# A change to a kernel

A Trainium2 kernel in raw Bass. Each change is traced through the code before it is run; then its result is given, and at the end why.

## The inputs

The reference program's inputs, by name, type and shape:

~~~text
x: float32 [1250, 1024]
src: int32 [40000]
dst: int32 [40000]
L0_gnn_W: float32 [1024, 1024]
L0_gnn_b: float32 [1024]
L0_ffn_Wq: float32 [16, 1024, 64]
L0_ffn_Wk: float32 [16, 1024, 64]
L0_ffn_Wv: float32 [16, 8, 1024, 64]
L0_ffn_Wo: float32 [16, 8, 64, 1024]
L0_ffn_Wsel_v: float32 [16, 8, 1024]
L0_ffn_Wsel_o: float32 [16, 8, 1024]
L0_ffn_ln1_g: float32 [1024]
L0_ffn_ln1_b: float32 [1024]
L0_ffn_ln2_g: float32 [1024]
L0_ffn_ln2_b: float32 [1024]
L0_ffn_W1: float32 [1024, 512]
L0_ffn_b1: float32 [512]
L0_ffn_W2: float32 [512, 1024]
L0_ffn_b2: float32 [1024]
~~~

## The kernel

This version passes the check below. Parts that the changes do not touch are left out, as marked.

~~~python
from contextlib import ExitStack
import concourse.bass as bass
from concourse import mybir
ALU = mybir.AluOpType
ACT = mybir.ActivationFunctionType
AX_X = mybir.AxisListType.X
F32 = mybir.dt.float32
F16 = mybir.dt.float16
I32 = mybir.dt.int32
ds = bass.ds
N = 1250
D = 1024
E_EDGES = 40000
H, P, EX, F = 16, 64, 8, 512
NROT = 32
EPS = 1e-5
T = 125
NT = N // T
PITCH = 128
# ... lines 20 to 24 left out
HALF = D // 2
GROUPS = ((0, 4), (4, 4), (8, 2))
SX = 64.0
SW = 256.0
SQ = 16.0
# ... lines 30 to 32 left out
PAIRS = EX // 2
CH = 2
NCK = NT // CH
KU = NT // 2
SPLIT = 3
CHN = CH * T
# ... lines 39 to 52 left out
        self.engine, self.sem, self.base, self.n = engine, sem, 0, 0
# ... lines 54 to 68 left out
def build(nc, x, src, dst, dst_rows, wg, bg, wsel, wqkv, wo, w1, b1, w2, rowvecs, ctab, gtab, rtab, out):
# ... lines 70 to 74 left out
    with ctx:
        ps = ctx.enter_context(nc.psum_tensor("ps", [128, 8, 512], F32))
# ... lines 77 to 89 left out
        acc = arena[0:T, :].rearrange("p (t d) -> p t d", t=NT)
# ... lines 91 to 133 left out
        wo_hi = sb("wo_hi", [128, PAIRS, D], F16, att)
        wo_lo = sb("wo_lo", [128, PAIRS, D], F16, att)
        stage = sb("stage", [128, 2, D], F32, att)
        tok = sb("tok", [T, NT, TOKW], F16, att)
        vt = sb("vt", [T, NT, 2 * P + 2], F16, att)
# ... lines 139 to 142 left out
        qkT = sb("qkT", [128, 2, NT, PITCH], F16, att)
        qb = sb("qb", [P + 1, NT, PITCH], F16, att)
        kb = sb("kb", [P + 1, NT, PITCH], F16, att)
        mx = sb("mx", [T, 2], F32, att)
        pT_hi = sb("pT_hi", [T, 2, NT, CH, PITCH], F16, att)
        pT_lo = sb("pT_lo", [T, 2, NT, CH, PITCH], F16, att)
        p32 = sb("p32", [T, 2, 2 * CHN], F32, att)
        go_b = sb("go_b", [128, 2, PAIRS, CHN], F32, att)
        og32 = sb("og32", [128, PAIRS, CHN], F32, att)
        og_hi = sb("og_hi", [128, 2, PAIRS, CH, PITCH], F16, att)
        og_lo = sb("og_lo", [128, 2, PAIRS, CH, PITCH], F16, att)
        rsum = sb("rsum", [T, CH], F32, att)
        o_part = sb("o_part", [T, CH, P], F32, att)
# ... lines 156 to 220 left out
        att_pads = sem("att_pads")
        proj_ready = sem("proj_ready")
        qk_pass = sem("qk_pass")
        rope_ready = sem("rope_ready")
        v32_ready = sem("v32_ready")
# ... lines 226 to 234 left out
        qm_turned = sem("qm_turned")
        qb_ready = sem("qb_ready")
# ... lines 237 to 239 left out
        av_ready = sem("av_ready")
        rs_ready = sem("rs_ready")
        opart_ready = sem("opart_ready")
        o32_ready = sem("o32_ready")
        ot_ready = sem("ot_ready")
        og_ready = sem("og_ready")
        og_hi_ready = sem("og_hi_ready")
        og_pair_ready = sem("og_pair_ready")
        go_in0 = sem("go_in0")
        go_in1 = sem("go_in1")
        o_ready = sem("o_ready")
        acc_added = sem("acc_added")
# ... lines 252 to 263 left out
        x1_in1 = sem("x1_in1")
        fin_ready = sem("fin_ready")
        fin_out0 = sem("fin_out0")
        fin_out1 = sem("fin_out1")
# ... lines 268 to 273 stand in the diff
            return w[ds(h, 1)].rearrange("o p k n -> (o p) k n") if not isinstance(h, int) else w[h]
        def columns(row, a, b, n):
            step = b - a
# ... lines 277 to 282 stand in the diff
            return ap.rearrange("p a b -> p (a b)")
        block = ctx.enter_context(nc.Block())
        def tile_rows(dram, t):
            return dram[ds(t * T, T), :]
        def turned_view(par, bank=0):
# ... lines 288 to 290 left out
        def _(sp):
            sp.dma_start(gconst[:, :], gtab).then_inc(const_in, 16)
            sp.dma_start(consts[:, :], ctab).then_inc(const_in, 16)
            sp.dma_start(rows_i[:, :, :], dst_rows).then_inc(edges_in, 16)
            sp.dma_start(edges_i[:, 0, :], src).then_inc(edges_in, 16)
            sp.dma_start(edges_i[:, 1, :], dst).then_inc(edges_in, 16)
            for t in range(2):
                sp.dma_start(xb[:, t, :], tile_rows(x, t)).then_inc(x_in[t], 16)
            sp.dma_start(bias_g[:, :], bg.partition_broadcast(T)).then_inc(bias_in, 16)
            with sp.Fori(1, NT // 2) as g:
                for par in range(2):
                    sp.wait_ge(turned, 2 * g + par - 1)
                    sp.dma_start(xb[:, par, :], tile_rows(x, 2 * g + par)).then_inc(x_in[par], 16)
            with sp.Fori(0, NT // 2) as g:
                for par in range(2):
                    sp.wait_ge(h_lo_ready, NT)
                    sp.wait_ge(x1_out[par], g * 16)
                    sp.wait_ge(xn_ready, NT + 2 * g)
                    sp.dma_start(xb[:, par, :], tile_rows(x, 2 * g + par)).then_inc(x_in[par], 16)
                for par in range(2):
                    sp.wait_ge(x1_ready, 2 * g + par + 1)
                    sp.dma_start(tile_rows(x1_dram, 2 * g + par), xb[:, par, :]).then_inc(x1_out[par], 16)
            for par in range(2):
                sp.wait_ge(x1_out[par], 16 * (NT // 2))
            n_chunks = KD + PAIRS
            def load_chunk(h, c):
                if c < KD:
                    sp.dma_start(stage[:, c % 2, 0:WQKV], head_of(wqkv, h)[:, c, :]).then_inc(w_in[c % 2], 16)
                else:
                    sp.dma_start(stage[:, c % 2, :], head_of(wo, h)[:, c - KD, :]).then_inc(w_in[c % 2], 16)
            sp.wait_ge(goT_out, 16)
            sp.dma_start(rope[:, :, :], rtab).then_inc(rope_in, 16)
            load_chunk(0, 0)
            load_chunk(0, 1)
            with sp.Fori(0, H - 1) as h:
                for c in range(n_chunks):
                    sp.wait_ge(w_split, SPLIT * n_chunks * h + SPLIT * (c + 1))
                    load_chunk(h + (c + 2) // n_chunks, (c + 2) % n_chunks)
# ... lines 329 to 335 stand in the diff
                    sp.wait_ge(mlp_split, SPLIT * (c - 1))
                sp.dma_start(mlp_stage[:, c % 2, 0:width], w[:, k, :]).then_inc(mlp_in[c % 2], 16)
                if c == 1:
                    sp.dma_start(vecs[:, :, :], rowvecs.partition_broadcast(T)).then_inc(vecs_in, 16)
                    sp.dma_start(b1c[:, :], b1).then_inc(b1_in, 16)
            for t in range(NT):
                if t >= 2:
                    sp.wait_ge(fin_ready, t - 1)
                sp.dma_start(x1b[:, t % 2, :], x1_dram[t * T:(t + 1) * T, :]).then_inc(x1_in[t % 2], 16)
                if t >= 1:
                    sp.wait_ge(fin_ready, t)
                    sp.dma_start(out[(t - 1) * T:t * T, :], fin[:, (t - 1) % 2, :]).then_inc(fin_out[(t - 1) % 2], 16)
            sp.wait_ge(fin_ready, NT)
            sp.dma_start(out[(NT - 1) * T:NT * T, :], fin[:, (NT - 1) % 2, :]).then_inc(fin_out[(NT - 1) % 2], 16)
            for par in range(2):
                sp.wait_ge(fin_out[par], 16 * (NT // 2))
        @block.gpsimd
        def _(pool):
# ... lines 354 to 364 stand in the diff
                pool.memset(buf[:, :, :, T:PITCH], 0.0).then_inc(pads_ready, 1)
            for buf in (aT_hi, aT_lo):
                pool.memset(buf[:, :, :, T:PITCH], 0.0).then_inc(pads_ready, 1)
# ... lines 368 to 377 left out
            pool.sem_inc(wg_split, 1)
# ... lines 379 to 390 left out
                if k >= 1:
                    pool.wait_ge(sel_in[(k - 1) % 2], 16 * ((k - 1) // 2 + 1))
                    split(wsel_hi[:, k - 1, :], wsel_lo[:, k - 1, :], sel_stage[:, (k - 1) % 2, :], sel_split, SPLIT * (k - 1))
# ... lines 394 to 405 stand in the diff
            with pool.Fori(0, H) as h:
                for c in range(n_chunks):
# ... lines 408 to 420 stand in the diff
                pool.wait_ge(mlp_in[c % 2], 16 * (c // 2 + 1))
                if c < KD:
                    split(w1_hi[:, c, :], w1_lo[:, c, :], mlp_stage[:, c % 2, 0:F], mlp_split, SPLIT * c)
                else:
                    split(w2_hi[:, c - KD, :], w2_lo[:, c - KD, :], mlp_stage[:, c % 2, :], mlp_split, SPLIT * c)
        def stats_of(dve, chain, par, tile, sems):
            for j in range(2):
                chain.done(dve.bn_stats(stats[:, par, j, :], tile[:, j * HALF:(j + 1) * HALF]))
            chain.wait()
            chain.step(dve.bn_aggr(mv[:, par, :], stats[:, par, :, :]))
            dve.tensor_scalar(var[:, par:par + 1], mv[:, par, 1:2], EPS, None, ALU.add).then_inc(sems, 1)
        @block.vector
        def _(dve):
# ... lines 434 to 465 left out
            for g in range(NT // 2):
# ... lines 467 to 469 left out
                for par in range(2):
                    dve.wait_ge(std_ready, 2 * g + par + 1)
                    chain.step(dve.reciprocal(rstd[:, par:par + 1], std[:, par:par + 1]))
                    dve.tensor_scalar(xb[:, par, :], xb[:, par, :], mv[:, par, 0:1], rstd[:, par:par + 1],
                                      ALU.subtract, ALU.mult).then_inc(xn_ready, 1)
# ... lines 475 to 485 left out
            def a_low(b, par):
                dve.wait_ge(a_hi_ready, b + 1)
                for first, n in GROUPS:
                    into = aT_lo[:, ds(b, 1), first:first + n, 0:T]
                    sums = ps[0:T, 3 * par + first // 4, 0:n * T].rearrange("p (a b c) -> p a b c", a=1, b=n)
# ... lines 491 to 513 left out
            dve.sem_inc(dis_ready, 1)
            dve.wait_ge(bias_in, 16)
            with dve.Fori(0, NT // 2) as g:
                for par in range(2):
# ... lines 518 to 520 left out
                    dve.scalar_tensor_tensor(xb[:, par, :], ps[0:T, 2 * par:2 * par + 2, :].rearrange("p a b -> p (a b)"),
                                             1.0 / (SX * SW), bias_g[:, :], ALU.mult, ALU.add).then_inc(hb_ready, 1)
                for par in range(2):
                    t = 2 * g + par
                    dve.wait_ge(h_hi_ready, t + 1)
                    dve.scalar_tensor_tensor(h_lo[:, ds(t, 1), :].rearrange("p a b -> p (a b)"), xb[:, par, :],
                                             dis[:, 1, ds(t, 1)], h_hi[:, ds(t, 1), :].rearrange("p a b -> p (a b)"),
                                             ALU.mult, ALU.subtract).then_inc(h_lo_ready, 1)
            for g in range(NT // 2):
                for par in range(2):
# ... lines 531 to 533 left out
                    dve.scalar_tensor_tensor(
                        xb[:, par, :], ps[0:T, 2 * par:2 * par + 2, :].rearrange("p a b -> p (a b)"),
                        dis[:, 2, ds(t, 1)], xb[:, par, :], ALU.mult, ALU.add).then_inc(x1_ready, 1)
                    dve.wait_ge(x1_ready, t + 1)
                    stats_of(dve, chain, par, xb[:, par, :], var_ready)
                for par in range(2):
# ... lines 540 to 544 left out
                    dve.tensor_scalar(xn[:, par, :], xb[:, par, :], mv[:, par, 0:1], rstd[:, par:par + 1],
                                      ALU.subtract, ALU.mult).then_inc(xn_ready, 1)
# ... lines 547 to 573 left out
            chain.step(dve.tensor_tensor(a8, a8, b8, ALU.add))
            chain.step(dve.tensor_tensor(sig8, sig8, a8, ALU.mult))
            dve.tensor_copy(gv[:, :, :], sig[:, :, 0:H * EX]).then_inc(gates_ready, 1)
            for first, n in GROUPS:
                dve.wait_ge(go_turned, NT)
                last = dve.tensor_copy(goT[:, first:first + n, :],
                                       ps[:, 4 + first // 4, 0:n * T].rearrange("p (a b) -> p a b", a=n))
            last.then_inc(goT_ready, 1)
            for par in range(2):
# ... lines 583 to 588 stand in the diff
                    qk = qk32[:, par, :, :]
                    half = NROT // 2
                    def table(first, n):
                        return rope[:, i:i + 1, first:first + n].to_broadcast([T, 2, n])
                    dve.wait_ge(qk_pass, NT * h + i + 1)
                    if i:
                        dve.wait_ge(rope_ready, NT * h + i)
                    dve.tensor_tensor(rot[:, 0, :, :], qk[:, :, 0:NROT], table(0, NROT), ALU.mult)
                    dve.tensor_tensor(rot[:, 1, :, 0:half], qk[:, :, half:NROT], table(NROT, half), ALU.mult)
                    chain.step(dve.tensor_tensor(rot[:, 1, :, half:NROT], qk[:, :, 0:half], table(NROT + half, half),
# ... lines 599 to 604 left out
                    dve.tensor_reduce(v32[:, par, :], vprod[:, :, :].rearrange("p e c -> p c e"), AX_X, ALU.add)\
                        .then_inc(v32_ready, 1)
                def second_half(i):
                    par = i % 2
                    dve.wait_ge(tok_hi, NT * h + i + 1)
                    dve.tensor_tensor(columns(tok[:, i, :], Q_LO, K_LO, P), qk32[:, par, :, :],
                                      columns(tok[:, i, :], Q_HI, K_HI, P), ALU.subtract).then_inc(tok_ready, 1)
                    dve.wait_ge(vt_hi, NT * h + i + 1)
                    dve.scalar_tensor_tensor(vt[:, i, P:2 * P], v32[:, par, :], SQ / (SX * SW), vt[:, i, 0:P],
                                             ALU.mult, ALU.subtract).then_inc(vt_ready, 1)
                def take_kb(i):
                    dve.wait_ge(qkT_ready, NT * h + i + 1)
                    dve.tensor_copy(kb[0:P, i, 0:T], ps16[0:P, 4 + i % 2, 2 * PITCH:2 * PITCH + T]).then_inc(kb_ready, 1)
                def row_max(i):
                    dve.wait_ge(smax_ready, NT * h + i + 1)
                    chain.done(dve.tensor_reduce(mx[:, 0:1], ps[0:T, 0:2, 0:4 * T], mybir.AxisListType.XY, ALU.max))
                    chain.step(dve.tensor_reduce(mx[:, 1:2], ps[0:T, 2, 0:2 * T], AX_X, ALU.max))
                    dve.tensor_scalar(tok[:, i, MAXC:MAXC + 1], mx[:, 0:1], mx[:, 1:2], -1.0 / SM, ALU.max, ALU.mult)\
                        .then_inc(max_ready, 1)
                def p_low(j, u):
# ... lines 625 to 630 stand in the diff
                    dve.reciprocal(rsum[:, :], values[:, :, 2 * P:2 * P + 1].rearrange("p s o -> p (s o)"))\
                        .then_inc(rs_ready, 1)
                    dve.wait_ge(opart_ready, NCK * h + j + 1)
                    for a in range(CH):
                        chain.done(dve.scalar_tensor_tensor(o32[:, a, 0, :], values[:, a, P:2 * P], rsum[:, a:a + 1],
                                                            o_part[:, a, :], ALU.mult, ALU.add))
                    chain.wait()
                    dve.tensor_copy(o32[:, :, 1, :], o32[:, :, 0, :]).then_inc(o32_ready, 1)
                def gated(j):
                    dve.wait_ge(ot_ready, NCK * h + j + 1)
                    dve.wait_ge(go_in[j % 2], 32 * (((NCK + 1 - j % 2) // 2) * h + j // 2 + 1))
                    oT = ps[:, AV, OT:OT + CHN].unsqueeze(1).to_broadcast([128, PAIRS, CHN])
                    dve.tensor_tensor(og32[:, :, :], go_b[:, j % 2, :, :], oT, ALU.mult).then_inc(og_ready, 1)
# ... lines 644 to 655 stand in the diff
                        first_half(i)
                    if 1 <= i <= NT:
# ... lines 658 to 684 stand in the diff
                chain.step(dve.reciprocal(rstd[:, par:par + 1], std[:, par:par + 1]))
# ... lines 686 to 692 stand in the diff
            for g in range(NT // 2):
                for par in range(2):
                    stats_of(dve, chain, par, acc[:, 2 * g + par, :], var_ready)
                for par in range(2):
                    t = 2 * g + par
                    normed(t, acc[:, t, :], 2 * NT, 0, 1).then_inc(y_ready, 1)
                for par in range(2):
                    t = 2 * g + par
                    dve.wait_ge(hi_ready, 2 * NT + t + 1)
                    dve.scalar_tensor_tensor(xT_lo[:, :, t:t + 1, 0:T], turned_view(par), SX,
                                             xT_hi[:, :, t:t + 1, 0:T], ALU.mult, ALU.subtract).then_inc(lo_ready, 1)
# ... lines 704 to 708 left out
            for g in range(NT // 2):
# ... lines 710 to 718 left out
                for par in range(2):
# ... lines 720 to 722 left out
                    dve.tensor_tensor(fin[:, par, :], fin[:, par, :], x1b[:, par, :], ALU.add).then_inc(fin_ready, 1)
        @block.scalar
        def _(act):
# ... lines 726 to 735 left out
            with act.Fori(0, NT // 2) as g:
                for par in range(2):
# ... lines 738 to 741 left out
                    for first, n in GROUPS:
                        sums = ps[0:T, 3 * par + first // 4, 0:n * T].rearrange("p (a b c) -> p a b c", a=1, b=n)
# ... lines 744 to 748 left out
            with act.Fori(0, NT // 2) as g:
                for par in range(2):
                    t = 2 * g + par
                    act.wait_ge(hb_ready, t + 1)
                    act.activation(h_hi[:, ds(t, 1), :].rearrange("p a b -> p (a b)"), xb[:, par, :], ACT.Copy,
                                   scale=dis[:, 1, ds(t, 1)]).then_inc(h_hi_ready, 1)
# ... lines 755 to 774 left out
            with act.Fori(0, H) as h:
                def load_gates(j):
                    for e in range(2):
                        rows = goT_dram[ds(EX * h, EX), CHN * j:CHN * (j + 1)].rearrange("(k e) n -> e k n", e=2)[e]
                        act.dma_start(go_b[P * e:P * (e + 1), j % 2, :, :], rows.partition_broadcast(P))\
                            .then_inc(go_in[j % 2], 16)
                act.wait_ge(og_ready, NCK * h)
                load_gates(0)
                load_gates(1)
                def take_qk(i):
# ... lines 785 to 788 left out
                    act.activation(qk32[:, par, :, :], qk, ACT.Copy, scale=SQ / (SX * SW))\
                        .then_inc(qk_pass, 1)
                def high_halves(i):
                    par = i % 2
                    act.wait_ge(rope_ready, NT * h + i + 1)
                    act.wait_ge(qm_turned, NCK * h)
                    act.activation(columns(tok[:, i, :], Q_HI, K_HI, P), qk32[:, par, :, :], ACT.Copy)
                    act.activation(tok[:, i, K_HI2:K_HI2 + P], qk32[:, par, 1, :], ACT.Copy).then_inc(tok_hi, 1)
                    act.wait_ge(v32_ready, NT * h + i + 1)
                    act.wait_ge(av_ready, NCK * h)
                    act.activation(vt[:, i, 0:P], v32[:, par, :], ACT.Copy, scale=SQ / (SX * SW)).then_inc(vt_hi, 1)
                def take_qkT(i):
                    act.wait_ge(tr_ready, NT * h + i + 1)
                    act.activation(qkT[:, :, i, 0:T], ps16[:, 4 + i % 2, 0:2 * PITCH]
                                   .rearrange("p (a c) -> p a c", a=2)[:, :, 0:T], ACT.Copy).then_inc(qkT_ready, 1)
                def exps(j, u):
                    n = KU * j + u
                    act.wait_ge(st_ready, KU * NCK * h + n + 1)
                    act.wait_ge(plo_ready, KU * NCK * h + max(n - 1, 0))
                    if u == 0:
                        act.wait_ge(av_ready, NCK * h + max(j - 1, 0))
                    scores = ps[0:T, 3 + n % 2, 0:2 * CHN]
                    act.activation(p32[:, n % 2, :], scores, ACT.Exp, bias=consts[0:T, C_LNP:C_LNP + 1],
                                   scale=1.0 / (SQ * SQ * P ** 0.5))
                    act.activation(pT_hi[:, j % 2, 2 * u:2 * u + 2, :, 0:T],
                                   scores.rearrange("p (t s c) -> p t s c", t=2, s=CH), ACT.Exp,
                                   bias=consts[0:T, C_LNP:C_LNP + 1], scale=1.0 / (SQ * SQ * P ** 0.5))\
                        .then_inc(exp_done, 1)
                for i in range(NT + 2):
                    if i < NT:
                        take_qk(i)
                    if 1 <= i <= NT:
# ... lines 821 to 845 stand in the diff
                    act.activation(std[:, par:par + 1], var[:, par:par + 1], ACT.Sqrt).then_inc(std_ready, 1)
                for par in range(2):
                    t = 2 * g + par
                    act.wait_ge(turned, 2 * NT + t + 1)
                    act.activation(xT_hi[:, :, t:t + 1, 0:T], turned_view(par), ACT.Copy, scale=SX).then_inc(hi_ready, 1)
            act.wait_ge(b1_ready, 1)
            for n, (first, tiles, f) in enumerate(hidden()):
# ... lines 853 to 856 left out
                act.activation(h32[:, n % 2, 0:tiles * T], product, ACT.Relu, bias=b1c[:, f:f + 1],
                               scale=SQ / (SX * SW))
                act.activation(hT_hi[:, f, first:first + tiles, 0:T], product.rearrange("p (a b) -> p a b", a=tiles),
                               ACT.Relu, bias=b1c[:, f:f + 1], scale=SQ / (SX * SW)).then_inc(h_hi2_ready, 1)
# ... lines 861 to 864 left out
        def _(pe):
# ... lines 866 to 957 left out
            with pe.Fori(0, NT // 2) as g:
                for par in range(2):
                    t = 2 * g + par
                    pe.wait_ge(exp_ready, 2 * g)
                    for k in range(KD):
                        for x_part, w_parts in ((xT_hi, (wsel_hi, wsel_lo)), (xT_lo, (wsel_hi,))):
                            for w_part in w_parts:
                                last = pe.matmul(ps[:, par, 0:2 * H * EX], flat(x_part[:, k, ds(t, 1), :]), w_part[:, k, :],
                                                 start=(k == 0 and x_part is xT_hi and w_part is wsel_hi),
                                                 stop=(k == KD - 1 and x_part is xT_lo))
                    last.then_inc(logits_ready, 1)
            pe.wait_ge(gates_ready, 1)
            for t in range(NT):
# ... lines 971 to 977 stand in the diff
                    par = i % 2
                    for k in range(KD):
                        for x_part, w_parts in ((xT_hi, (wqkv_hi, wqkv_lo)), (xT_lo, (wqkv_hi,))):
                            for w_part in w_parts:
                                start = k == 0 and x_part is xT_hi and w_part is wqkv_hi
                                stop = k == KD - 1 and x_part is xT_lo
                                pe.matmul(ps[:, 2 + par, 0:2 * P], x_part[:, k, i, :], w_part[:, k, 0:2 * P],
                                          start=start, stop=stop)
                                last = pe.matmul(ps[:, par, :], x_part[:, k, i, :], w_part[:, k, 2 * P:WQKV],
                                                 start=start, stop=stop)
                    last.then_inc(proj_ready, 1)
                def turn(i):
                    bank = 4 + i % 2
                    pe.wait_ge(tok_ready, NT * h + i + 1)
                    if i >= 2:
                        pe.wait_ge(qkT_ready, NT * h + i - 1)
                        pe.wait_ge(kb_ready, NT * h + i - 1)
                    pe.transpose(ps16[:, bank, 0:T], tok[:, i, Q_LO:Q_LO + 2 * P], ident16[0:T, 0:T])
                    pe.transpose(ps16[:, bank, PITCH:PITCH + T], tok[:, i, K_HI:K_HI + 2 * P], ident16[0:T, 0:T])
                    pe.transpose(ps16[0:P, bank, 2 * PITCH:2 * PITCH + T], tok[:, i, K_LO:K_LO + P], ident16[0:T, 0:T])\
                        .then_inc(tr_ready, 1)
                def rough_scores(i):
                    pe.wait_ge(max_ready, NT * h + i)
                    for first, n in GROUPS:
                        last = pe.matmul(ps[:, first // 4, 0:n * T], qkT[:, 0, i, :], qkT[:, 1, first:first + n, 0:T],
                                         start=True, stop=True)
                    last.then_inc(smax_ready, 1)
                def turn_maxima(j):
                    pe.wait_ge(max_ready, NT * h + CH * (j + 1))
                    pe.wait_ge(qb_ready, NCK * h + j)
                    for a in range(CH):
                        last = pe.transpose(ps16[0:P + 1, 2, QM + PITCH * a:QM + PITCH * a + T],
                                            tok[:, CH * j + a, Q_HI:MAXC + 1], ident16[0:T, 0:T])
                    last.then_inc(qm_turned, 1)
                def scores(j, u):
                    n = KU * j + u
                    pe.wait_ge(qb_ready, NCK * h + j + 1)
                    pe.wait_ge(exp_done, KU * NCK * h + max(n - 1, 0))
                    for a in range(2):
                        into = ps[:, 3 + n % 2, a * CHN:(a + 1) * CHN]
# ... lines 1018 to 1087 stand in the diff
                    pe.wait_ge(y_ready, t + 1)
                    if g:
                        pe.wait_ge(lo_ready, 2 * NT + 2 * g)
                    for k in range(KD):
                        last = pe.transpose(ps[:, 2 * par + k // 4, (k % 4) * PITCH:(k % 4) * PITCH + T],
                                            acc[:, t, k * 128:(k + 1) * 128], ident[0:T, 0:T])
                    last.then_inc(turned, 1)
            pe.wait_ge(mlp_split, SPLIT * KD)
            for n, (first, tiles, f) in enumerate(hidden()):
# ... lines 1097 to 1099 left out
                for k in range(KD):
                    for w_part, x_parts in ((w1_hi, (xT_hi, xT_lo)), (w1_lo, (xT_hi,))):
                        for x_part in x_parts:
                            last = pe.matmul(ps[:, 4 + n % 4, 0:tiles * T], w_part[:, k, f * 128:(f + 1) * 128],
                                             x_part[:, k, first:first + tiles, 0:T],
# ... lines 1105 to 1111 stand in the diff
                if t >= 2:
                    pe.wait_ge(var_ready, 3 * NT + t - 1)
                for k in range(F // 128):
                    for h_part, w_parts in ((hT_hi, (w2_hi, w2_lo)), (hT_lo, (w2_hi,))):
                        for w_part in w_parts:
                            for half in range(2):
                                last = pe.matmul(ps[:, 4 + 2 * (t % 2) + half, :], h_part[:, k, t, :],
                                                 w_part[:, k, half * HALF:(half + 1) * HALF],
                                                 start=(k == 0 and h_part is hT_hi and w_part is w2_hi),
                                                 stop=(k == F // 128 - 1 and h_part is hT_lo))
                last.then_inc(z_ready, 1)
def constants():
# ... lines 1124 to 1135 left out
    half = NROT // 2
# ... lines 1137 to 1178 left out
~~~

## The check

Each version is built for the chip and then run in the instruction-level simulator with its race detector on. The run must end, and the outputs must be finite and agree with the reference within bounds. A version can fail by a data race, a semaphore race, a deadlock, NaN or inf, wrong values, a read of memory that it has not written, or a refusal by the build. The simulator fills memory that was never written with NaN and refuses most reads of bytes that still belong to an earlier tile.

## Change 1, to the kernel above

~~~diff
--- before.py
+++ after.py
@@ -268,6 +268,8 @@
         w_in, go_in = (w_in0, w_in1), (go_in0, go_in1)
         sel_in, mlp_in, x1_in, fin_out = (sel_in0, sel_in1), (mlp_in0, mlp_in1), (x1_in0, x1_in1), (fin_out0, fin_out1)
         ps16 = ps[:, :, :].rearrange("p a b -> p (a b)").bitcast(F16).rearrange("p (a b) -> p a b", a=8)
+        PER_HEAD = 2 * NT
+        LATE = 2 * 2 * CH
         AV, OT = 5, CH * (2 * P + 1)
         QM = 512
         def head_of(w, h):
@@ -277,6 +279,24 @@
             return row[:, a:a + 2 * step].rearrange("p (x c) -> p x c", x=2)[:, :, 0:n]
         def p_block(j, u):
             return p32[:, (KU * j + u) % 2, :].rearrange("p (t s c) -> p t s c", t=2, s=CH)
+        def steps_of(j):
+            sc = [("scores", 0, u) for u in range(KU)]
+            rough = [("rough", 0, CH * (j + 1) + a) for a in range(CH)]
+            weigh = [("weigh", j - 1, a) for a in range(CH)]
+            turn, turn_max = [("turn outputs", j - 1, 0)], [("turn maxima", j + 1, 0)]
+            o = [("output", j - 2 if j >= 2 else NCK - 1, n) for n in range(2 * CH)]
+            if j == 0:
+                return (sc[0:2] + rough[0:1] + sc[2:4] + o[1:2] + sc[4:] + rough[1:] + o[2:3] + turn_max + o[3:])
+            if j == 1:
+                return (sc[0:2] + weigh + sc[2:4] + rough[0:1] + sc[4:] + turn + rough[1:] + turn_max)
+            if j < NCK - 1:
+                return (sc[0:2] + o[0:1] + sc[2:4] + rough[0:1] + weigh[0:1] + sc[4:] + weigh[1:] + rough[1:] + o[1:2]
+                        + turn + turn_max + o[2:])
+            last = [("weigh", j, a) for a in range(CH)]
+            return (sc[0:2] + o[0:1] + sc[2:4] + weigh[0:1] + sc[4:] + weigh[1:] + o[1:2] + turn + o[2:3] + last + o[3:]
+                    + [("turn outputs", j, 0)])
+        def output_count(h, j, n):
+            return PER_HEAD * h + 2 * CH * ((j + 2) % NCK) + n
         def hidden():
             return [(first, tiles, f) for first, tiles in GROUPS for f in range(F // 128)]
         def flat(ap):
@@ -329,7 +349,7 @@
             for c in range(n_chunks - 2):
                 sp.wait_ge(w_split, SPLIT * n_chunks * (H - 1) + SPLIT * (c + 1))
                 load_chunk(H - 1, c + 2)
-            sp.wait_ge(acc_added, 20 * H)
+            sp.wait_ge(acc_added, PER_HEAD * H + LATE)
             chunks = [(w1, k, F) for k in range(KD)] + [(w2, k, D) for k in range(F // 128)]
             for c, (w, k, width) in enumerate(chunks):
                 if c >= 2:
@@ -354,11 +374,11 @@
             def split(hi, lo, staged, steps_done, n, gate=None):
                 if gate is not None:
                     pool.sem_inc(gate, 1)
-                pool.tensor_scalar(staged, staged, SW, 0.0, ALU.mult, ALU.add).then_inc(steps_done, 1)
+                pool.tensor_scalar(hi, staged, SW, 0.0, ALU.mult, ALU.add).then_inc(steps_done, 1)
                 pool.wait_ge(steps_done, n + 1)
                 if gate is not None:
                     pool.sem_inc(gate, 1)
-                pool.tensor_copy(hi, staged).then_inc(steps_done, 1)
+                pool.tensor_scalar(staged, staged, SW, 0.0, ALU.mult, ALU.add).then_inc(steps_done, 1)
                 pool.wait_ge(steps_done, n + 2)
                 pool.tensor_tensor(lo, staged, hi, ALU.subtract).then_inc(steps_done, 1)
             for buf in (xT_hi, xT_lo):
@@ -394,12 +414,12 @@
             pool.wait_ge(sel_in[(KD - 1) % 2], 16 * (KD // 2))
             split(wsel_hi[:, KD - 1, :], wsel_lo[:, KD - 1, :], sel_stage[:, (KD - 1) % 2, :], sel_split, SPLIT * (KD - 1))
             pool.wait_ge(goT_out, 16)
-            for buf in (qkT[:, :, :, T:PITCH], qb[:, :, T:PITCH], kb[:, :, T:PITCH], og_hi[:, :, :, :, T:PITCH],
-                        og_lo[:, :, :, :, T:PITCH], pT_hi[:, :, :, :, T:PITCH], pT_lo[:, :, :, :, T:PITCH]):
+            for buf in (wo_hi[:, :, :], wo_lo[:, :, :], og_hi[:, :, :, :, :], og_lo[:, :, :, :, :],
+                        qkT[:, :, :, T:PITCH], qb[:, :, T:PITCH], kb[:, :, T:PITCH], pT_hi[:, :, :, :, T:PITCH], pT_lo[:, :, :, :, T:PITCH]):
                 pool.memset(buf, 0.0).then_inc(att_pads, 1)
-            pool.wait_ge(att_pads, 7)
+            pool.wait_ge(att_pads, 9)
             pool.memset(kb[P:P + 1, :, 0:T], SM).then_inc(att_pads, 1)
-            pool.wait_ge(att_pads, 8)
+            pool.wait_ge(att_pads, 10)
             pool.memset(vt[:, :, 2 * P:2 * P + 2], 1.0).then_inc(att_pads, 1)
             pool.memset(tok[:, :, MAXC + 1:K_LO], 0.0).then_inc(att_pads, 1)
             n_chunks = KD + PAIRS
@@ -408,13 +428,13 @@
                     if c == 0:
                         pool.wait_ge(proj_ready, NT * h)
                     if c == KD:
-                        pool.wait_ge(o_ready, 2 * NT * h)
+                        pool.wait_ge(o_ready, PER_HEAD * h + LATE)
                     pool.wait_ge(w_in[c % 2], 16 * (n_chunks // 2 * h + c // 2 + 1))
                     if c < KD:
                         split(wqkv_hi[:, c, :], wqkv_lo[:, c, :], stage[:, c % 2, 0:WQKV], w_split, SPLIT * n_chunks * h + SPLIT * c, split_gate)
                     else:
                         split(wo_hi[:, c - KD, :], wo_lo[:, c - KD, :], stage[:, c % 2, :], w_split, SPLIT * n_chunks * h + SPLIT * c, split_gate)
-            pool.wait_ge(acc_added, 2 * NT * H)
+            pool.wait_ge(acc_added, PER_HEAD * H + LATE)
             for buf in (hT_hi, hT_lo):
                 pool.memset(buf[:, :, :, T:PITCH], 0.0).then_inc(att_pads, 1)
             for c in range(KD + F // 128):
@@ -583,6 +603,8 @@
                 dve.wait_ge(x1_out[par], 16 * (NT // 2))
             dve.wait_ge(rope_in, 16)
             dve.wait_ge(goT_out, 16)
+            dve.wait_ge(att_pads, 12)
+            dve.sem_inc(og_pair_ready, 2)
             with dve.Fori(0, H) as h:
                 def first_half(i):
                     par = i % 2
@@ -625,6 +647,11 @@
                     dve.wait_ge(exp_done, KU * NCK * h + KU * j + u + 1)
                     dve.tensor_tensor(pT_lo[:, j % 2, 2 * u:2 * u + 2, :, 0:T], p_block(j, u),
                                       pT_hi[:, j % 2, 2 * u:2 * u + 2, :, 0:T], ALU.subtract).then_inc(plo_ready, 1)
+                def add_out(j, n):
+                    dve.wait_ge(o_ready, output_count(h, j, n) + 1)
+                    into = acc[:, CH * j + n // 2, (n % 2) * HALF:(n % 2 + 1) * HALF]
+                    dve.scalar_tensor_tensor(into, ps[0:T, 6 + n % 2, :], 1.0 / (SQ * SW), into, ALU.mult, ALU.add)\
+                        .then_inc(acc_added, 1)
                 def sums(j):
                     values = ps[0:T, AV, 0:OT].rearrange("p (s c) -> p s c", s=CH)
                     dve.wait_ge(av_ready, NCK * h + j + 1)
@@ -644,12 +671,6 @@
                     dve.wait_ge(og_hi_ready, NCK * h + j + 1)
                     dve.tensor_tensor(og_lo[:, j % 2, :, :, 0:T], og32[:, :, :].rearrange("p a (s c) -> p a s c", s=CH),
                                       og_hi[:, j % 2, :, :, 0:T], ALU.subtract).then_inc(og_pair_ready, 1)
-                def add_out(j, a, half):
-                    n = 4 * j + 2 * a + half
-                    dve.wait_ge(o_ready, 2 * NT * h + n + 1)
-                    into = acc[:, CH * j + a, half * HALF:(half + 1) * HALF]
-                    dve.scalar_tensor_tensor(into, ps[0:T, 6 + half, :], 1.0 / (SQ * SW), into, ALU.mult, ALU.add)\
-                        .then_inc(acc_added, 1)
                 chain.enter(h, NT * 2 + NT * 2 + NCK * 2)
                 for i in range(NT + 2):
                     if i < NT:
@@ -658,27 +679,31 @@
                         second_half(i - 1)
                     if i >= 2:
                         take_kb(i - 2)
-                for a in range(CH):
-                    row_max(a)
-                for j in range(NCK + 2):
-                    if j < NCK:
-                        for u in range(KU):
-                            p_low(j, u)
-                    if j + 1 < NCK:
-                        row_max(CH * (j + 1))
-                    if 1 <= j <= NCK:
-                        sums(j - 1)
-                    if j + 1 < NCK:
-                        row_max(CH * (j + 1) + 1)
-                    if j >= 2:
-                        add_out(j - 2, 0, 0)
-                        add_out(j - 2, 0, 1)
-                    if 1 <= j <= NCK:
-                        gated(j - 1)
-                    if j >= 2:
-                        add_out(j - 2, 1, 0)
-                        add_out(j - 2, 1, 1)
+                for n in range(3):
+                    add_out(3, n)
+                row_max(0)
+                add_out(3, 3)
+                row_max(1)
+                add_out(4, 0)
+                for j in range(NCK):
+                    for what, of, n in steps_of(j):
+                        if what == "scores":
+                            p_low(j, n)
+                        if what == "rough":
+                            row_max(n)
+                        if what == "weigh" and n == CH - 1:
+                            sums(of)
+                        if what == "turn outputs":
+                            gated(of)
+                        if what == "output":
+                            add_out(of, n)
             chain.leave(H)
+            for j in (3, 4):
+                for n in range(2 * CH):
+                    dve.wait_ge(o_ready, output_count(H, j, n) + 1)
+                    into = acc[:, CH * j + n // 2, (n % 2) * HALF:(n % 2 + 1) * HALF]
+                    dve.scalar_tensor_tensor(into, ps[0:T, 6 + n % 2, :], 1.0 / (SQ * SW), into, ALU.mult, ALU.add)\
+                        .then_inc(acc_added, 1)
             def normed(t, tile, count, gain, shift):
                 par = t % 2
                 dve.wait_ge(std_ready, count + t + 1)
@@ -686,7 +711,7 @@
                 chain.step(dve.tensor_scalar(tile, tile, mv[:, par, 0:1], rstd[:, par:par + 1], ALU.subtract, ALU.mult))
                 chain.step(dve.tensor_tensor(tile, tile, vecs[:, gain, :], ALU.mult))
                 return dve.tensor_tensor(tile, tile, vecs[:, shift, :], ALU.add)
-            dve.wait_ge(acc_added, 2 * NT * H)
+            dve.wait_ge(acc_added, PER_HEAD * H + LATE)
             dve.wait_ge(vecs_in, 16)
             dve.wait_ge(b1_in, 16)
             dve.tensor_scalar(b1c[:, :], b1c[:, :], SQ, None, ALU.mult).then_inc(b1_ready, 1)
@@ -821,25 +846,34 @@
                         high_halves(i - 1)
                     if i >= 2:
                         take_qkT(i - 2)
-                for j in range(NCK + 1):
-                    if j < NCK:
-                        act.wait_ge(qm_turned, NCK * h + j + 1)
-                        act.activation(qb[:, CH * j:CH * (j + 1), 0:T], ps16[0:P + 1, 2, QM:QM + CH * PITCH]
-                                       .rearrange("p (a c) -> p a c", a=CH)[:, :, 0:T], ACT.Copy).then_inc(qb_ready, 1)
-                        for u in range(KU):
-                            exps(j, u)
-                    if j >= 1:
-                        values = ps[0:T, AV, 0:OT].rearrange("p (s c) -> p s c", s=CH)
-                        act.wait_ge(rs_ready, NCK * h + j)
-                        for a in range(CH):
-                            last = act.activation(o_part[:, a, :], values[:, a, 0:P], ACT.Copy, scale=rsum[:, a:a + 1])
-                        last.then_inc(opart_ready, 1)
-                        act.wait_ge(og_ready, NCK * h + j)
-                        act.wait_ge(o_ready, 2 * NT * h + 4 * max(j - 2, 0))
-                        act.activation(og_hi[:, (j - 1) % 2, :, :, 0:T], og32[:, :, :]
-                                       .rearrange("p a (s c) -> p a s c", s=CH), ACT.Copy).then_inc(og_hi_ready, 1)
-                        if j + 1 < NCK:
-                            load_gates(j + 1)
+                def take_maxima(j):
+                    act.wait_ge(qm_turned, NCK * h + j + 1)
+                    act.activation(qb[:, CH * j:CH * (j + 1), 0:T], ps16[0:P + 1, 2, QM:QM + CH * PITCH]
+                                   .rearrange("p (a c) -> p a c", a=CH)[:, :, 0:T], ACT.Copy).then_inc(qb_ready, 1)
+                def part_of_sums(j):
+                    values = ps[0:T, AV, 0:OT].rearrange("p (s c) -> p s c", s=CH)
+                    act.wait_ge(rs_ready, NCK * h + j + 1)
+                    for a in range(CH):
+                        last = act.activation(o_part[:, a, :], values[:, a, 0:P], ACT.Copy, scale=rsum[:, a:a + 1])
+                    last.then_inc(opart_ready, 1)
+                def gated(j):
+                    act.wait_ge(og_ready, NCK * h + j + 1)
+                    act.wait_ge(o_ready, output_count(h, j - 2, 0) + 2 * CH if j >= 2 else PER_HEAD * h + LATE)
+                    act.activation(og_hi[:, j % 2, :, :, 0:T], og32[:, :, :].rearrange("p a (s c) -> p a s c", s=CH),
+                                   ACT.Copy).then_inc(og_hi_ready, 1)
+                    if j + 2 < NCK:
+                        load_gates(j + 2)
+                take_maxima(0)
+                for j in range(NCK):
+                    for what, of, n in steps_of(j):
+                        if what == "scores":
+                            exps(j, n)
+                        if what == "turn maxima":
+                            take_maxima(of)
+                        if what == "weigh" and n == CH - 1:
+                            part_of_sums(of)
+                        if what == "turn outputs":
+                            gated(of)
             for g in range(NT // 2):
                 for par in range(2):
                     act.wait_ge(var_ready, 2 * NT + 2 * g + par + 1)
@@ -971,7 +1005,22 @@
                 pe.transpose(ps[:, 4 + t // 4, (t % 4) * T:(t % 4 + 1) * T], sig[:, t, H * EX:2 * H * EX], ident[0:T, 0:T])\
                     .then_inc(go_turned, 1)
             n_chunks = KD + PAIRS
-            pe.wait_ge(att_pads, 10)
+            def output(h, j, n):
+                half, a = n % 2, n // 2
+                pe.wait_ge(og_pair_ready, NCK * h + (j + 2) % NCK + 1)
+                if not (j == 3 and n < 2):
+                    pe.wait_ge(acc_added, output_count(h, j, n) - 1)
+                elif not isinstance(h, int):
+                    pe.wait_ge(acc_added, PER_HEAD * h)
+                for k in range(PAIRS):
+                    for o_part_, w_parts in ((og_hi, (wo_hi, wo_lo)), (og_lo, (wo_hi,))):
+                        for w_part in w_parts:
+                            last = pe.matmul(ps[:, 6 + half, :], o_part_[:, j % 2, k, a, :],
+                                             w_part[:, k, half * HALF:(half + 1) * HALF],
+                                             start=(k == 0 and o_part_ is og_hi and w_part is wo_hi),
+                                             stop=(k == PAIRS - 1 and o_part_ is og_lo))
+                last.then_inc(o_ready, 1)
+            pe.wait_ge(att_pads, 12)
             pe.wait_ge(goT_ready, 1)
             with pe.Fori(0, H) as h:
                 def project(i):
@@ -1018,70 +1067,65 @@
                         pe.matmul(into, qkT[:, 1, 2 * u + a, :], qkT[:, 0, CH * j:CH * (j + 1), 0:T], start=True, stop=False)
                         last = pe.matmul(into, kb[:, 2 * u + a, :], qb[:, CH * j:CH * (j + 1), 0:T], start=False, stop=True)
                     last.then_inc(st_ready, 1)
-                def weigh(j):
+                def weigh(j, a):
                     pe.wait_ge(plo_ready, KU * NCK * h + KU * (j + 1))
                     pe.wait_ge(og_ready, NCK * h + j)
                     if j == 0:
                         pe.wait_ge(vt_ready, NT * (h + 1))
-                    for a in range(CH):
-                        for t in range(NT):
-                            for part in (pT_hi, pT_lo):
-                                last = pe.matmul(ps[:, AV, a * (2 * P + 1):(a + 1) * (2 * P + 1)], part[:, j % 2, t, a, :],
-                                                 vt[:, t, 0:2 * P + 1], start=(t == 0 and part is pT_hi),
-                                                 stop=(t == NT - 1 and part is pT_lo))
-                    last.then_inc(av_ready, 1)
+                    for t in range(NT):
+                        for part in (pT_hi, pT_lo):
+                            last = pe.matmul(ps[:, AV, a * (2 * P + 1):(a + 1) * (2 * P + 1)], part[:, j % 2, t, a, :],
+                                             vt[:, t, 0:2 * P + 1], start=(t == 0 and part is pT_hi),
+                                             stop=(t == NT - 1 and part is pT_lo))
+                    if a == CH - 1:
+                        last.then_inc(av_ready, 1)
                 def turn_outputs(j):
                     pe.wait_ge(o32_ready, NCK * h + j + 1)
                     for a in range(CH):
                         last = pe.transpose(ps[:, AV, OT + a * T:OT + (a + 1) * T], flat(o32[:, a, :, :]), ident[0:T, 0:T])
                     last.then_inc(ot_ready, 1)
-                def outputs(j, a):
-                    for half in range(2):
-                        n = 4 * j + 2 * a + half
-                        pe.wait_ge(og_pair_ready, NCK * h + j + 1)
-                        pe.wait_ge(acc_added, 2 * NT * h + max(n - 1, 0))
-                        for k in range(PAIRS):
-                            for o_part_, w_parts in ((og_hi, (wo_hi, wo_lo)), (og_lo, (wo_hi,))):
-                                for w_part in w_parts:
-                                    last = pe.matmul(ps[:, 6 + half, :], o_part_[:, j % 2, k, a, :],
-                                                     w_part[:, k, half * HALF:(half + 1) * HALF],
-                                                     start=(k == 0 and o_part_ is og_hi and w_part is wo_hi),
-                                                     stop=(k == PAIRS - 1 and o_part_ is og_lo))
-                        last.then_inc(o_ready, 1)
                 pe.wait_ge(w_split, SPLIT * n_chunks * h + SPLIT * KD)
-                for i in range(NT + 2):
-                    if i < NT:
-                        if i >= 2:
-                            pe.wait_ge(v32_ready, NT * h + i - 1)
-                            pe.wait_ge(qk_pass, NT * h + i - 1)
-                        project(i)
+                pe.wait_ge(og_ready, NCK * h)
+                for i in range(NT):
+                    if i >= 2:
+                        pe.wait_ge(v32_ready, NT * h + i - 1)
+                        pe.wait_ge(qk_pass, NT * h + i - 1)
+                    project(i)
                     if i >= 2:
                         turn(i - 2)
+                output(h, 3, 0)
+                turn(NT - 2)
+                output(h, 3, 1)
+                turn(NT - 1)
+                output(h, 3, 2)
                 pe.wait_ge(v32_ready, NT * (h + 1))
                 pe.wait_ge(qk_pass, NT * (h + 1))
                 pe.wait_ge(qkT_ready, NT * (h + 1))
                 pe.wait_ge(kb_ready, NT * (h + 1))
-                for a in range(CH):
-                    rough_scores(a)
-                for j in range(NCK + 2):
-                    if j < NCK:
-                        turn_maxima(j)
-                        for u in range(KU):
-                            scores(j, u)
-                    if j + 1 < NCK:
-                        rough_scores(CH * (j + 1))
-                    if 1 <= j <= NCK:
-                        weigh(j - 1)
-                    if j + 1 < NCK:
-                        rough_scores(CH * (j + 1) + 1)
+                rough_scores(0)
+                output(h, 3, 3)
+                rough_scores(1)
+                output(h, 4, 0)
+                turn_maxima(0)
+                for j in range(NCK):
                     if j == 2:
                         pe.wait_ge(w_split, SPLIT * n_chunks * (h + 1))
-                    if j >= 2:
-                        outputs(j - 2, 0)
-                    if 1 <= j <= NCK:
-                        turn_outputs(j - 1)
-                    if j >= 2:
-                        outputs(j - 2, 1)
+                    for what, of, n in steps_of(j):
+                        if what == "scores":
+                            scores(j, n)
+                        if what == "rough":
+                            rough_scores(n)
+                        if what == "turn maxima":
+                            turn_maxima(of)
+                        if what == "weigh":
+                            weigh(of, n)
+                        if what == "turn outputs":
+                            turn_outputs(of)
+                        if what == "output":
+                            output(h, of, n)
+            for j in (3, 4):
+                for n in range(2 * CH):
+                    output(H, j, n)
             for g in range(NT // 2):
                 for par in range(2):
                     t = 2 * g + par
@@ -1105,7 +1149,7 @@
                                              start=(k == 0 and w_part is w1_hi and x_part is xT_hi),
                                              stop=(k == KD - 1 and w_part is w1_lo))
                 last.then_inc(hs_ready, 1)
-            pe.wait_ge(att_pads, 12)
+            pe.wait_ge(att_pads, 14)
             pe.wait_ge(mlp_split, SPLIT * (KD + F // 128))
             pe.wait_ge(h_lo2_ready, len(hidden()))
             for t in range(NT):
~~~

### Trace

1. Hunks in order.
- Constants PER_HEAD = 20 and LATE = 8; helpers `steps_of` and `output_count`.
- SP: the MLP loads wait on `acc_added` 20H+8.
- Pool `split`: `hi` is written straight from `staged`, then `staged` is scaled.
- Pool memsets: `wo_hi`, `wo_lo` and the whole of `og_hi`, `og_lo`; `att_pads` counts 9, 10, 12, 14.
- Pool: the `wo` split waits on `o_ready` 20h+8, the MLP pads on `acc_added`.
- DVE: `sem_inc(og_pair_ready, 2)`; `add_out` follows the new schedule (banks 6, 7 into `acc`), with eight adds after the loop.
- ACT: the same schedule for `qb`, `o_part`, `og_hi` and `go_b`.
- PE: `output(h, j, n)` delayed; outputs of blocks 3 and 4 fall in the next head, and the last head's after the loop.

2. `split`: does the in-place scale overtake the read of `staged`? `pool.wait_ge(steps_done, n + 1)` stands between them, and n+2 before the subtraction. The Trainium skill's GPSIMD page says completion is what a wait on the semaphore sees, and each pair has such a wait. Still three increments, so SPLIT = 3 holds. `hi` is the f16 rounding of 256·staged either way.

3. Pads. Nine memsets, `wait_ge(att_pads, 9)`, one on `kb` makes 10, `vt` and `tok` make 12; DVE and PE wait for 12. Two MLP memsets make 14, and PE waits for 14. The full memset of `og_*` covers columns T:PITCH, so the pads keep zeros.

4. Output numbering. `output_count` gives j=3: 20h+0..3; j=4: +4..7; j=0: +8..11; j=1: +12..15; j=2: +16..19. PE issues (3,0..3) and (4,0) before the blocks, then o[1:2], o[2:3], o[3:] of block 4 at j=0, none at j=1, four of block 0 at j=2, of block 1 at j=3, of block 2 at j=4. That is 5+3+12 = 20, in numbered order. DVE walks the same list.

5. `og_pair_ready`. It begins at 2, so head 0's outputs of 3 and 4 (waits 1 and 2) pass on zero `og` and zero `wo`, and add zero. Block 0 waits for 5h+3, met by `gated(0)` of head h; block 3 of head h, read at head h+1, waits for 5(h+1)+1, met by `gated(3)`. Who initialises `acc` before those adds is in lines left out.

6. Does any buffer of `og` get overwritten early? ACT `gated(j)` for j>=2 waits for `output_count(h, j-2, 0) + 4`, the four outputs of the same parity. For j=0, 1 it waits for 20h+8, the end of late blocks 3 and 4. `og_lo` follows through `og_hi_ready`. Ordered.

7. `wo`: Pool rewrites it after `o_ready` 20h+8, when the late outputs have read the old weights; PE waits for `w_split` of the whole head at j == 2, before block 0. Pool's wait needs only outputs issued by step 0, so no cycle arises.

8. Deadlock at the head's start? `output(h, 3, 2)` waits for `acc_added` 20h+1, i.e. `add_out(3, 0)`, which on DVE follows `take_kb(9)`, which needs `turn(9)`. PE issues `turn(NT - 1)` before `output(h, 3, 2)`, so it moves. `rough_scores(0)`, `output(3,3)` (needs 20h+2), `rough_scores(1)`, `output(4,0)` (20h+3) match DVE's three adds, `row_max(0)`, add, `row_max(1)`, add.

9. Middle trip j=2. PE: scores 0, 1, output(0,0), scores 2, 3, rough, weigh a=0, score 4, weigh a=1, rough, output 1, turn outputs 1, maxima 3, outputs 2, 3. DVE: p_low 0, 1, add, p_low 2, 3, row_max, p_low 4, sums(1), row_max, add, `gated(1)`, adds. ACT: exps, part of sums, gated, `take_maxima(3)`. Each wait names an item issued earlier on the other queue. Bank 2 is rewritten by rough scores only after `scores(j, 0)` waited for `qb_ready`.

10. Bank 5 is shared by AV and by `turn` of odd i. The new `pe.wait_ge(og_ready, NCK * h)` before projection holds PE until DVE's `gated(4)` of the previous head has read oT. Inside a head, `weigh(j)` waits for `og_ready` 5h+j. `exps` on `pT_hi` of parity j waits for `av_ready` of block j-2. All closed.

11. Banks 6 and 7 in the loop. Output number m uses the bank of m-2, so it needs m-1 adds; `output_count(h, j, n) - 1` is m-1. For (3,0) and (3,1) the loop takes `pe.wait_ge(acc_added, PER_HEAD * h)`, so all earlier adds are done. Head 0 waits for 0; `goT_ready` covers the earlier reads of banks 4 to 6.

12. The same after the loop, `output(H, j, n)` with H = 16, an int. For j=3, n=0 and 1 the first condition is false, and `elif not isinstance(h, int)` is false also. No wait on `acc_added` is issued. Is something else holding these two? The remaining wait is `og_pair_ready` >= 5·16+1 = 81. It starts at 2 and gains 5 per head, so 81 is reached by `gated(3)` of head 15.

13. DVE's order in the last step of head 15: p_low and adds (2,0), (2,1) interleaved, with `sums(3)` before add (2,1), then `gated(3)`, add (2,2), `sums(4)` ending in `o32_ready`, add (2,3), `gated(4)`. PE's order: output(2,2), weigh(4), output(2,3), `turn_outputs(4)`, then `output(H, 3, 0)`, `output(H, 3, 1)`.

14. Bank 6: `output(H, 3, 0)` overwrites what add (2,2) reads. PE passed `turn_outputs(4)`, which waits for `o32_ready` of block 4, issued on DVE after that add, so an indirect order exists. Bank 7: `output(H, 3, 1)` overwrites number 20·15+19, read by add (2,3). That add comes after `o32_ready` on DVE, and only its own `acc_added` and `gated(4)`'s `og_ready`, `og_pair_ready` (82) follow it. PE waits for none of them before `output(H, 3, 1)`; `output(H, 3, 2)` is the first to ask for `acc_added` 321.

15. So DVE's read of `ps[0:T, 7, :]` and PE's matmul with start set on bank 7 are unordered. The twelve matmuls of `output(H, 3, 0)` make an actual overlap less likely but order nothing. The PSUM page states that a TensorE write and a VectorE read of one bank and quadrant at once is a collision, and that such accesses need a semaphore guard.

16. The rest: `acc_added` ends at 20H+8, as SP, Pool and DVE expect; the final adds wait for `output_count(H, j, n) + 1` and match. Later transposes use banks 0 to 3 after `y_ready`.

17. Weighing: no deadlock, missing write or illegal operand shows in the printed lines. One fault stands on every schedule: after the loop, the write of bank 7 has no order with the last add of head 15. The forecast is that the race detector reports it; values would probably be right if the timing were kind.

Verdict before the run: it fails with a data race (chance of passing: 8 in 100).

### Result

The version failed with a data race.

~~~text
PsumBankConflict: PSUM bank conflict (core 0): DVE READ(ps) and the earlier PE WRITE(ps) both use PSUM bank 7, partitions 0-31, and nothing orders them: the earlier instruction is PE instruction #20399 and engine DVE is only synchronized with PE instructions through #20379.
Prior Instruction I-6186 :  PE Matmult out=[dt.float32@ps_set+3584:[[4096, 128], [1, 512]]] in=[dt.float16@wo_hi_set+1536:[[4096, 128], [1, 512]], dt.float16@og_lo_set+1280:[[2048, 128], [1, 128]]] start_tensor_calc=False stop_tensor_calc=False tile_size=(128, 128) tile_position=(0, 0) 
Current Instruction I-2294 : DVE TensorScalarPtr wait:S[o_ready]>=R[DVE_tmp_2291] out=[dt.float32@arena_set+5632:[[10240, 125], [1, 512]]] in=[dt.float32@ps_set+3584:[[4096, 125], [1, 512]], 0.000244140625, dt.float32@arena_set+5632:[[10240, 125], [1, 512]]] op0=AluOpType.mult reverse0=False op1=AluOpType.add reverse1=False apply_transpose=False is_tensor_scalar_addr=False is_scalar_tensor_tensor=True is_tensor_tensor_scan=False negate_second_output=False  update:S[acc_added]++1
~~~

## Trying a fix

Steps 12 to 15 found this: PE #20399 is a matmul of `output(H, 3, 1)` (`og_lo` offset 1280, bank 7), and the DVE read is head 15's add (2,3), at `acc` offset 5632. The integer `h` skips the wait; PE must see `acc_added` reach 320.

~~~diff
--- before.py
+++ after.py
@@ -1011,5 +1011,5 @@
                 if not (j == 3 and n < 2):
                     pe.wait_ge(acc_added, output_count(h, j, n) - 1)
-                elif not isinstance(h, int):
+                else:
                     pe.wait_ge(acc_added, PER_HEAD * h)
                 for k in range(PAIRS):
~~~

Both `output(H, 3, 0)` and `output(H, 3, 1)` now wait for `acc_added` 320, which add (2,3) of head 15 completes, so bank 7 is free. That add needs only `output(h, 2, 3)`, issued earlier on PE, so no cycle arises. Calls inside the loop keep their wait, and later counts stay unchanged. The remaining risk is a fault in the tail or MLP, which the first report may have hidden; the printed counts there agree. Chance of passing: 91 in 100.

The patched version passed the check.

The pass confirms that the missing `acc_added` wait was the reported fault and that the printed tail runs to its end in the simulator; the patched version was not run on a chip. The patch cures the fault. It gives up the possible overlap of `output(H, 3, 0)` with add (2, 3), since bank 6 was already ordered. "That add needs only `output(h, 2, 3)`" is too narrow: on DVE it also stands behind `sums(4)`, whose `weigh(4, a)` PE also issues earlier, so there is still no cycle.

## Why change 1 failed

The rule is the Trainium skill's, on its PSUM page: guard by bank and quadrant, because the hardware does not arbitrate. On a chip the add could read wrong data when the two overlap, or when the write comes first (not run). Before the change, `outputs` waited on `acc_added` on every call, and no output was issued after the head loop.

The trace in hindsight. Steps 12 to 15 decided it and hold: step 12 found both branches false for the int head, and step 14 separated bank 6, which has an indirect order, from bank 7, which has none. Step 5's initial `acc` rests on left-out lines; step 11's account of banks 6 and 7 before head 0 does so in part. The patched version's pass, with only this wait changed, supports the schedule, pad counts and `split` order in the simulator.

To carry over. When a loop body's helper is also called after the loop, evaluate its wait conditions for the call's actual argument type and index, and check that each PSUM bank's last reader in the loop is ordered, directly or through other waits, before the first write after it.
